# A change to a kernel

A Trainium2 kernel in raw Bass. Each change is traced through the code before it is run; then its result is given, and at the end why.

## The inputs

The reference program's inputs, by name, type and shape:

~~~text
x: float32 [12500, 256]
src: int32 [200000]
dst: int32 [200000]
L0_gnn_eps: float32 [1]
L0_gnn_W1: float32 [256, 512]
L0_gnn_b1: float32 [512]
L0_gnn_W2: float32 [512, 256]
L0_gnn_b2: float32 [256]
L0_gnn_gamma: float32 [256]
L0_gnn_beta: float32 [256]
L0_ffn_gate_w: float32 [256, 8]
L0_ffn_gate_b: float32 [8]
L0_ffn_w1: float32 [8, 256, 1024]
L0_ffn_b1: float32 [8, 1024]
L0_ffn_w2: float32 [8, 1024, 256]
L0_ffn_b2: float32 [8, 256]
~~~

## The kernel

This version passes the check below. Parts that the changes do not touch are left out, as marked.

~~~python
from contextlib import ExitStack
import numpy as np
import concourse.bass as bass
from concourse import mybir
ALU = mybir.AluOpType
ACT = mybir.ActivationFunctionType
AX = mybir.AxisListType
RMAX = bass.bass_isa.ReduceOp.max
F32 = mybir.dt.float32
F16 = mybir.dt.float16
I32 = mybir.dt.int32
U32 = mybir.dt.uint32
U8 = mybir.dt.uint8
P = 128
N = 12500
D = 256
NE = 200000
NX = 8
F = 1024
CAP = -(-5 * N // (4 * NX))
DK = D // P
# ... lines 22 to 24 left out
QT = 4
QN = QT * P
NQ = -(-N // QN)
NB = NQ * QT
ET = -(-NE // P)
EFULL = NE // P
ETAIL = NE - EFULL * P
GT = 8
RG = 4
NG = -(-ET // (GT * RG)) * RG
EP = NG * GT
PAD_DST = NB * P - QN + 255
SLOTS = QN * -(-CAP // QN)
# ... lines 38 to 44 stand in the diff
SKIP = float(1 << 24)
assert NQ % R5 == 0 and NG % RG == 0 and D == 2 * P and PAD_DST >= N
def walk(engine, stages, count, ring):
    def step(s):
        for stage, lag in stages:
            if 0 <= s - lag < count:
                stage(s - lag, (s - lag) % ring, (s - lag) // ring)
    for s in range(ring):
        step(s)
    with engine.Fori(1, count // ring - 1) as it:
        for j in range(ring):
            for stage, lag in stages:
                stage(it * ring + j - lag, (j - lag) % ring, it if j >= lag else it - 1)
    for s in range(count - ring, count + max(lag for _, lag in stages)):
        step(s)
def wait_count(engine, sem, value, register, step=1):
    if isinstance(value, int):
        engine.wait_ge(sem, value)
    else:
        engine.wait_ge(sem, register)
        engine.reg_add(register, register, step)
def counter(engine, name, start):
    register = engine.alloc_register(name)
    engine.reg_mov(register, start)
    return register
def at(q, n=1):
    return bass.ds(q * n, n)
def kernel_program(nc, x, src, dst, src_tail, dst_tail, eps, W1, b1, W2, b2, gamma, beta, gate_w, gate_b,
                   w1, xb1, w2, xb2, out):
    table = nc.dram_tensor("table", (NB * P, 2 * D), F16, kind="Internal").ap()
    buf = nc.dram_tensor("slot_rows", (NX * SLOTS, ROW), F32, kind="Internal").ap()
    with ExitStack() as whole:
        def keep(name, shape, dt):
            return whole.enter_context(nc.sbuf_tensor(name, shape, dt))
# ... lines 79 to 81 left out
        with ExitStack() as gnn:
            def hold(name, shape, dt):
                return gnn.enter_context(nc.sbuf_tensor(name, shape, dt))
            nodes = hold("nodes", [P, NQ, QT * D], F32)
            src_all = hold("src_all", [P, EP], I32)
            dst_all = hold("dst_all", [P, EP], F32)
            ctl = hold("ctl", [P, NG], I32)
            base = hold("base", [P, NB], F32)
            iota = hold("iota", [P, P], F16)
            stats = hold("stats", [P, DK, NQ * 6], F32)
# ... lines 92 to 97 left out
            stage_norm(nc, x, src, dst, src_tail, dst_tail, eps, W1, b1, W2, b2, gamma, beta, table,
                       ident, onesf, epsc, nodes, src_all, dst_all, ctl, base, iota, W1s, W2s, b1s, b2s, gam, bet)
            stage_edges(nc, table, buf, ident, nodes, src_all, dst_all, ctl, base, iota, stats, W1s, W2s, b1s, b2s)
            stage_route(nc, x, gate_w, gate_b, buf, out, ident, onesf, epsc, nodes, stats, gam, bet)
        stage_experts(nc, buf, w1, xb1, w2, xb2, out, ident)
def stage_norm(nc, x, src, dst, src_tail, dst_tail, eps, W1, b1, W2, b2, gamma, beta, table,
               ident, onesf, epsc, nodes, src_all, dst_all, ctl, base, iota, W1s, W2s, b1s, b2s, gam, bet):
    with ExitStack() as ctx:
        def sb(name, shape, dt):
            return ctx.enter_context(nc.sbuf_tensor(name, shape, dt))
        def sem(name):
            return ctx.enter_context(nc.semaphore(name))
        xin = sb("n_xin", [P, R5, QT, D], F32)
        pair = sb("n_pair", [P, R5, QT, 2 * D], F16)
        st = sb("n_st", [P, R5, QT, 6], F32)
        mv = sb("n_mv", [P, R5, QT, 2], F32)
        sd = sb("n_sd", [P, R5, QT], F32)
        off = sb("n_off", [P, R5, QT], F32)
        epsl = sb("n_epsl", [P, 1], F32)
        rsl = sb("n_rsl", [P, R5, QT], F32)
        selfs = sb("n_selfs", [P, 1], F32)
        epsb = sb("n_epsb", [P, 1], F32)
# ... lines 120 to 129 left out
        s_x = [sem(f"n_x{j}") for j in range(R5)]
        s_tab = [sem(f"n_tab{j}") for j in range(R5)]
        s_pad, s_src, s_dst, s_w, s_eps = sem("n_pad"), sem("n_src"), sem("n_dst"), sem("n_w"), sem("n_eps_in")
        s_self, s_epsc, s_const, s_id = sem("n_self"), sem("n_epsc"), sem("n_const"), sem("n_id")
        s_stat, s_var, s_std, s_rst, s_xn = sem("n_stat"), sem("n_var"), sem("n_std"), sem("n_rst"), sem("n_xn")
        s_hi, s_term, s_lo = sem("n_hi"), sem("n_term"), sem("n_lo")
        s_ext, s_all, s_rng = sem("n_ext_s"), sem("n_all"), sem("n_rng")
        with nc.Block() as block:
            @block.sync
            def _(sp):
                def load(q, j, rnd):
                    if not (isinstance(rnd, int) and rnd == 0):
                        sp.wait_ge(s_lo, q - R5 + 1)
                        sp.wait_ge(s_term, q - R5 + 1)
                    if isinstance(q, int) and q == NQ - 1:
                        sp.dma_start(xin[:, j, 0, :], x[q * QN:q * QN + P, :]).then_inc(s_x[j], 16)
                        sp.dma_start(xin[0:N - q * QN - P, j, 1, :], x[q * QN + P:N, :]).then_inc(s_x[j], 16)
                    else:
                        sp.dma_start(xin[:, j, :, :],
                                     x[at(q, QN), :].rearrange("(t p) d -> p t d", p=P)).then_inc(s_x[j], 16)
                def store(q, j, rnd):
                    sp.wait_ge(s_lo, q + 1)
                    sp.dma_start(table[at(q, QN), :].rearrange("(t p) d -> p t d", p=P),
                                 pair[:, j, :, :]).then_inc(s_tab[j], 16)
                sp.dma_start(epsb[:, :], eps.unsqueeze(0).broadcast_to((P, 1))).then_inc(s_eps, 16)
# ... lines 155 to 163 left out
                with sp.Fori(1, NQ // R5 - 1) as it:
                    for j in range(R5):
                        store(it * R5 + j - R5, j, it - 1)
                        load(it * R5 + j, j, it)
                for q in range(NQ - R5, NQ):
                    store(q - R5, q % R5, q // R5 - 1)
                    load(q, q % R5, q // R5)
                for q in range(NQ - R5, NQ):
                    store(q, q % R5, q // R5)
                for j in range(R5):
                    sp.wait_ge(s_tab[j], 16 * (NQ // R5))
                sp.wait_ge(s_src, 32)
            @block.gpsimd
# ... lines 177 to 183 stand in the diff
                nc.gpsimd.iota(base[:, :], pattern=[[P, NB]], base=0, channel_multiplier=0,
                               allow_small_or_imprecise_dtypes=True).then_inc(s_const, 1)
                nc.gpsimd.iota(iota[:, :], pattern=[[1, P]], base=0, channel_multiplier=0,
                               allow_small_or_imprecise_dtypes=True).then_inc(s_const, 1)
                pool.wait_ge(s_id, 1)
                nc.gpsimd.affine_select(out=ident[:, :], in_=ident[:, :], compare_op=ALU.not_equal, fill=1.0,
                                        base=0, pattern=[[-1, P]], channel_multiplier=1).then_inc(s_id, 1)
                def term(q, j, rnd):
                    wait_count(pool, s_xn, q + 1, normed)
                    nc.gpsimd.tensor_tensor(nodes[:, at(q), :].rearrange("p a b -> p (a b)"),
                                            xin[:, j, :, :].rearrange("p t d -> p (t d)"),
                                            selfs[:, 0:1].broadcast_to((P, QT * D)), ALU.mult).then_inc(s_term, 1)
                def extremes(q, j, rnd):
# ... lines 197 to 199 left out
                                                       ext[:, :, :].rearrange("p a g -> p (a g)"), P,
                                                       RMAX).then_inc(s_all, 1)
                normed = counter(pool, "n_normed", R5 + 1)
                pool.wait_ge(s_self, 1)
                walk(pool, [(term, 0), (extremes, 0)], NQ, R5)
                pool.wait_ge(s_id, 2)
                pool.wait_ge(s_const, 4)
            @block.scalar
            def _(act):
                act.dma_start(W1s[:, :, :], W1.rearrange("(k p) f -> p k f", p=P)).then_inc(s_w, 16)
                act.dma_start(W2s[:, :, :], W2.rearrange("(k p) f -> p k f", p=P)).then_inc(s_w, 16)
                with nc.allow_non_contiguous_dma(reason="small vectors"):
                    for tile, vector in ((b1s, b1), (b2s, b2), (gam, gamma), (bet, beta)):
# ... lines 213 to 219 stand in the diff
                    for t in range(QT):
                        ins = nc.scalar.activation(xin[:, j, t, :], xin[:, j, t, :], ACT.Identity,
                                                   bias=off[:, j, t:t + 1], scale=rsl[:, j, t:t + 1])
                    ins.then_inc(s_xn, 1)
# ... lines 224 to 238 stand in the diff
                    if isinstance(q, int) and q == NQ - 1:
                        dve.wait_ge(s_x[j], 16 * rnd + 32)
                    else:
                        dve.wait_ge(s_x[j], rnd * 16 + 16)
                    for t in range(QT):
                        ins = nc.vector.bn_stats(st[:, j, t, :], xin[:, j, t, :])
                    ins.then_inc(s_stat, 1)
                    wait_count(dve, s_stat, q + 1, stat_seen)
                    for t in range(QT):
                        ins = nc.vector.bn_aggr(mv[:, j, t, :], st[:, j, t, :])
                    ins.then_inc(s_var, 1)
                def norm(q, j, rnd):
                    dve.wait_ge(s_std, q + 1)
                    nc.vector.reciprocal(rsl[:, j, :], sd[:, j, :]).then_inc(s_rst, 1)
                    dve.wait_ge(s_rst, q * 2 + 1)
                    nc.vector.scalar_tensor_tensor(out=off[:, j, :], in0=mv[:, j, :, 0], scalar=-1.0,
# ... lines 255 to 263 stand in the diff
                    if q == 3:
                        dve.wait_ge(s_dst, 32)
                        nc.vector.tensor_copy(dst_all[:, :], dsti[:, :]).then_inc(s_rng, 1)
                        dve.wait_ge(s_rng, 1)
                        by_group = dst_all[:, :].rearrange("p (g t) -> p g t", t=GT)
                        nc.vector.tensor_reduce(low_of[:, :], by_group, AX.X, ALU.min).then_inc(s_ext, 1)
                        nc.vector.tensor_reduce(ext[:, 1, :], by_group, AX.X, ALU.max).then_inc(s_ext, 1)
                        dve.wait_ge(s_ext, 2)
                        nc.vector.tensor_scalar(ext[:, 0, :], low_of[:, :], -1.0, None, ALU.mult).then_inc(s_ext, 1)
                    if q == NQ - R5:
                        link = [1]
                        def then(ins):
# ... lines 276 to 279 left out
                        nc.vector.tensor_scalar(blki[:, 0, :], allx[:, 0, :], -1.0, None, ALU.mult).then_inc(s_rng, 1)
# ... lines 281 to 291 left out
                        then(nc.vector.tensor_scalar(packed[:, 0, :], blks[:, 1, :], 128.0, 128.0, ALU.mult, ALU.add))
                        then(nc.vector.scalar_tensor_tensor(out=packed[:, 1, :], in0=sfs[:, :], scalar=16384.0,
                                                            in1=packed[:, 0, :], op0=ALU.mult, op1=ALU.add))
                        nc.vector.tensor_tensor(ctl[:, :], packed[:, 1, :], blks[:, 0, :], ALU.add)
                walk(dve, [(stat, 0), (norm, 1), (low, 2), (ranges, 0)], NQ, R5)
def stage_edges(nc, table, buf, ident, nodes, src_all, dst_all, ctl, base, iota, stats, W1s, W2s, b1s, b2s):
    with ExitStack() as ctx:
        def sb(name, shape, dt):
            return ctx.enter_context(nc.sbuf_tensor(name, shape, dt))
        def psum(name, shape, dt):
            return ctx.enter_context(nc.psum_tensor(name, shape, dt))
        def sem(name):
            return ctx.enter_context(nc.semaphore(name))
# ... lines 305 to 313 stand in the diff
        zero = sb("e_zero", [P, ZR * ROW], F32)
        sums = psum("e_sums", [P, 2, 2 * D], F32)
        turned = psum("e_turned", [P, DK, QN], F32)
        up = psum("e_up", [P, 2, QN], F32)
        down = psum("e_down", [P, DK, QN], F32)
# ... lines 319 to 328 stand in the diff
            def _(sp):
                sp.wait_ge(s_zero, 1)
                with sp.Fori(0, NX * SLOTS // (P * ZR)) as c:
                    sp.wait_ge(s_got[0], c * (16 * GT) + 16 * GT)
                    sp.dma_start(buf[at(c, P * ZR), :].rearrange("(p r) d -> p (r d)", p=P),
                                 zero[:, :]).then_inc(s_zeroed, 16)
                sp.wait_ge(s_zeroed, 16 * (NX * SLOTS // (P * ZR)))
            @block.gpsimd
            def _(pool):
                free = pool.alloc_register("free")
                have = pool.alloc_register("have")
                pool.reg_mov(free, 1)
                pool.reg_mov(have, 1)
                nc.gpsimd.memset(zero[:, :], 0.0).then_inc(s_zero, 1)
                with pool.Fori(0, NG // RG) as it:
                    for r in range(RG):
                        pool.wait_ge(s_free, free)
                        pool.reg_add(free, free, 1)
                        nc.gpsimd.tensor_copy(idx[:, r, :], src_all[:, at(it * RG + r, GT)]).then_inc(s_idx, 1)
                        pool.wait_ge(s_idx, have)
                        pool.reg_add(have, have, 1)
                        for t in range(GT):
                            pool.indirect_dma_start(
                                got[:, r, t, :], None, table,
                                bass.IndirectOffsetOnAxis(ap=idx[:, r, t:t + 1], axis=0)).then_inc(s_got[r], 16)
            @block.tensor
            def _(pe):
# ... lines 356 to 370 stand in the diff
                            pe.wait_ge(s_mid, q * H1C + c - 1)
                        for k in range(DK):
                            ins = nc.tensor.matmul(up[:, c % 2, :], W1s[:, k, c * P:(c + 1) * P], hT[:, k, :],
                                                   start=(k == 0), stop=(k == DK - 1))
                        ins.then_inc(s_up, 1)
                    pe.wait_ge(s_mid, q * H1C + H1C)
                    for c in range(DK):
                        for k in range(H1C):
# ... lines 379 to 384 stand in the diff
                        first = pe.snap(word % 128)
                        end = pe.snap((word // 128) % 128)
                        whole = pe.snap(word // 16384)
                        pe.wait_ge(s_got[r], it * (16 * GT) + 16 * GT)
                        with pe.Fori(first, end):
                            half = pe.snap(turn) % 2
                            pe.wait_ge(s_hot, turn)
# ... lines 392 to 410 stand in the diff
                        nc.scalar.activation(mid[:, c, :], up[:, c % 2, :], ACT.Relu,
                                             bias=b1s[:, c:c + 1]).then_inc(s_mid, 1)
                    act.wait_ge(s_down, q + 1)
                    for c in range(DK):
                        nc.scalar.activation(
                            nodes[:, at(q), c * QN:(c + 1) * QN].rearrange("p a b -> p (a b)"), down[:, c, :],
                            ACT.Identity, bias=b2s[:, c:c + 1]).then_inc(s_h2, 1)
                with act.Fori(0, NQ) as q:
                    mlp(q)
            @block.vector
            def _(dve):
                turn = dve.alloc_register("turn")
                done = dve.alloc_register("done")
                last = dve.alloc_register("last")
# ... lines 425 to 442 stand in the diff
                with dve.Fori(0, NG // RG) as it:
                    for r in range(RG):
                        word = dve.value_load(ctl[0:1, at(it * RG + r)], min_val=0, max_val=1 << 20)
                        first = dve.snap(word % 128)
                        end = dve.snap((word // 128) % 128)
                        whole = dve.snap(word // 16384)
# ... lines 449 to 462 stand in the diff
                            half = dve.snap((dve.snap(turn) + 1) % 2)
# ... lines 464 to 491 stand in the diff
            return ctx.enter_context(nc.sbuf_tensor(name, shape, dt))
        def psum(name, shape, dt):
            return ctx.enter_context(nc.psum_tensor(name, shape, dt))
        def sem(name):
            return ctx.enter_context(nc.semaphore(name))
        bnv = sb("r_bnv", [P, DK, 2], F32)
        bns = sb("r_bns", [P, DK], F32)
        bnr = sb("r_bnr", [P, DK], F32)
        scale = sb("r_scale", [P, DK], F32)
        ms = sb("r_ms", [P, DK], F32)
        shift = sb("r_shift", [P, DK], F32)
        gw = sb("r_gw", [P, DK, NX], F32)
# ... lines 504 to 507 left out
        xin = sb("r_xin", [P, R5, QT, D], F32)
        row = sb("r_row", [P, R5, QT, ROW], F32)
        hbn = sb("r_hbn", [P, DK, QN], F32)
        xn = sb("r_xn", [P, QT, D], F32)
        xT = sb("r_xT", [P, DK, QN], F32)
        st = sb("r_st", [P, R5, QT, 6], F32)
        mv = sb("r_mv", [P, R5, QT, 2], F32)
        sd = sb("r_sd", [P, R5, QT], F32)
# ... lines 516 to 519 left out
        hot = sb("r_hot", [P, QT, NX], F32)
# ... lines 521 to 529 left out
        back = psum("r_back", [P, DK, QN], F32)
        logit = psum("r_logit", [P, QT, NX], F32)
        count = psum("r_count", [P, QT, NX], F32)
        s_gw, s_const, s_tri, s_rows, s_bn = sem("r_gw_s"), sem("r_const"), sem("r_tri_s"), sem("r_rows"), sem("r_bn")
        s_bnsd = sem("r_bnsd")
        s_x = [sem(f"r_x{j}") for j in range(R5)]
        s_out = [sem(f"r_out{j}") for j in range(R5)]
        s_scat = [sem(f"r_scat{j}") for j in range(R5)]
        s_hbn, s_turn, s_x2, s_var, s_std, s_rstd, s_xn, s_back, s_xT, s_logit = (
            sem("r_hbn_s"), sem("r_turn"), sem("r_x2_s"), sem("r_var"), sem("r_std"), sem("r_rstd"), sem("r_xn_s"),
            sem("r_back_s"), sem("r_xT_s"), sem("r_logit_s"))
        s_stat, s_hotv, s_hot, s_count, s_slotv, s_slot, s_node = (
            sem("r_stat"), sem("r_hotv"), sem("r_hot_s"), sem("r_count_s"), sem("r_slotv"), sem("r_slot_s"),
            sem("r_node_s"))
        with nc.Block() as block:
            @block.sync
            def _(sp):
                sp.dma_start(gw[:, :, :], gate_w.rearrange("(k p) e -> p k e", p=P)).then_inc(s_gw, 16)
                sp.dma_start(gb[:, :], gate_b.unsqueeze(0).broadcast_to((P, NX))).then_inc(s_gw, 16)
                def load(q, j, rnd):
                    if not (isinstance(rnd, int) and rnd == 0):
                        sp.wait_ge(s_x2, q - R5 + 1)
                    if isinstance(q, int) and q == NQ - 1:
                        sp.dma_start(xin[:, j, 0, :], x[q * QN:q * QN + P, :]).then_inc(s_x[j], 16)
                        sp.dma_start(xin[0:N - q * QN - P, j, 1, :], x[q * QN + P:N, :]).then_inc(s_x[j], 16)
                    else:
                        sp.dma_start(xin[:, j, :, :],
                                     x[at(q, QN), :].rearrange("(t p) d -> p t d", p=P)).then_inc(s_x[j], 16)
                def store(q, j, rnd):
                    sp.wait_ge(s_x2, q + 1)
                    if isinstance(q, int) and q == NQ - 1:
                        sp.dma_start(out[q * QN:q * QN + P, :], row[:, j, 0, 0:D]).then_inc(s_out[j], 16)
                        sp.dma_start(out[q * QN + P:N, :], row[0:N - q * QN - P, j, 1, 0:D]).then_inc(s_out[j], 16)
                    else:
                        sp.dma_start(out[at(q, QN), :].rearrange("(t p) d -> p t d", p=P),
                                     row[:, j, :, 0:D]).then_inc(s_out[j], 16)
                walk(sp, [(load, 0), (store, 3)], NQ, R5)
                for j in range(R5):
                    sp.wait_ge(s_out[j], 16 * (NQ // R5) + (16 if j == (NQ - 1) % R5 else 0))
            @block.gpsimd
            def _(pool):
                ready = counter(pool, "r_ready", R5 + 1)
                nc.gpsimd.memset(row[:, :, :, D + 3:D + 4], 0.0).then_inc(s_rows, 1)
                nc.gpsimd.memset(seen[:, :, :], 0.0).then_inc(s_const, 1)
                nc.gpsimd.iota(rev[:, :], pattern=[[-1, NX]], base=NX, channel_multiplier=0,
                               allow_small_or_imprecise_dtypes=True).then_inc(s_const, 1)
                nc.gpsimd.iota(node1[:, :], pattern=[[P, NB]], base=1, channel_multiplier=1,
                               allow_small_or_imprecise_dtypes=True).then_inc(s_const, 1)
                nc.gpsimd.affine_select(out=tri[:, :], in_=onesf[:, :], compare_op=ALU.is_ge, fill=0.0,
                                        base=0, pattern=[[1, P]], channel_multiplier=-1).then_inc(s_tri, 1)
                bound = pool.to_reg(NX * SLOTS - 1)
                def scatter(q, j, rnd):
                    wait_count(pool, s_slot, q + 1, ready)
                    for t in range(QT):
                        pool.indirect_dma_start(
                            buf, bass.IndirectOffsetOnAxis(ap=slots[:, j, t:t + 1], axis=0), row[:, j, t, :], None,
# ... lines 586 to 588 left out
                for j in range(R5):
                    pool.wait_ge(s_scat[j], 16 * QT * (NQ // R5))
            @block.tensor
            def _(pe):
                def turn(q, j, rnd):
# ... lines 594 to 600 left out
                    ins.then_inc(s_turn, 1)
# ... lines 602 to 610 left out
                def gate(q, j, rnd):
                    pe.wait_ge(s_xT, q + 1)
                    if not (isinstance(q, int) and q == 0):
                        pe.wait_ge(s_hot, q)
# ... lines 615 to 619 left out
                def counts(q, j, rnd):
                    pe.wait_ge(s_hot, q + 1)
# ... lines 622 to 630 left out
            def _(act):
                act.wait_ge(s_bn, 1)
                nc.scalar.activation(bns[:, :], bnv[:, :, 1], ACT.Sqrt, bias=epsc[:, 0:1]).then_inc(s_bnsd, 1)
                act.wait_ge(s_bn, 2)
                def norm(q, j, rnd):
                    if not (isinstance(q, int) and q == 0):
                        act.wait_ge(s_turn, q)
# ... lines 638 to 650 left out
                def std(q, j, rnd):
                    act.wait_ge(s_var, q + 1)
                    nc.scalar.activation(sd[:, j, :], mv[:, j, :, 1], ACT.Sqrt, bias=epsc[:, 0:1]).then_inc(s_std, 1)
                def columns(q, j, rnd):
# ... lines 655 to 657 left out
                    nc.scalar.activation(xT[:, :, :], back[:, :, :], ACT.Identity).then_inc(s_xT, 1)
                walk(act, [(columns, 3), (rows, 2), (norm, 0), (std, 1)], NQ, R5)
            @block.vector
            def _(dve):
# ... lines 662 to 667 left out
                nc.vector.tensor_tensor(scale[:, :], bnr[:, :], gam[:, :], ALU.mult).then_inc(s_node, 1)
                dve.wait_ge(s_node, 2)
                nc.vector.tensor_tensor(ms[:, :], bnv[:, :, 0], scale[:, :], ALU.mult).then_inc(s_node, 1)
                dve.wait_ge(s_node, 3)
                nc.vector.tensor_tensor(shift[:, :], bet[:, :], ms[:, :], ALU.subtract).then_inc(s_bn, 1)
# ... lines 673 to 676 left out
                def add(q, j, rnd):
                    dve.wait_ge(s_turn, q + 1)
# ... lines 679 to 685 left out
                    nc.vector.tensor_tensor(row[:, j, :, 0:D], turned[:, :, :], xin[:, j, :, :],
                                            ALU.add).then_inc(s_x2, 1)
# ... lines 688 to 690 left out
                    ins.then_inc(s_stat, 1)
                    wait_count(dve, s_stat, q + 1, stat_seen)
# ... lines 693 to 695 left out
                def norm(q, j, rnd):
                    dve.wait_ge(s_std, q + 1)
                    nc.vector.reciprocal(row[:, j, :, D], sd[:, j, :]).then_inc(s_rstd, 1)
# ... lines 699 to 702 left out
                def pick(q, j, rnd):
# ... lines 704 to 719 left out
                    nc.vector.tensor_tensor(hot[:, :, :], rev[:, :].unsqueeze(1).broadcast_to((P, QT, NX)),
                                            best[:, :].unsqueeze(2).broadcast_to((P, QT, NX)),
                                            ALU.is_equal).then_inc(s_hotv, 1)
# ... lines 723 to 725 left out
                    nc.vector.tensor_tensor(seen[:, QT, :], seen[:, QT - 1, :], hot[:, QT - 1, :],
                                            ALU.add).then_inc(s_hot, 1)
                def place(q, j, rnd):
# ... lines 729 to 733 left out
                    dve.wait_ge(s_hot, q + 1)
# ... lines 735 to 738 left out
                    nc.vector.tensor_scalar(over[:, :], pos[:, :], float(CAP), SKIP, ALU.is_gt,
                                            ALU.mult).then_inc(s_slotv, 1)
                    then(5, nc.vector.tensor_scalar(pad[:, :], node1[:, at(q, QT)], float(N), SKIP, ALU.is_gt,
                                                    ALU.mult))
                    nc.vector.tensor_scalar(row[:, j, :, D + 2], node1[:, at(q, QT)], 1.0, None,
                                            ALU.mult).then_inc(s_slotv, 1)
# ... lines 745 to 747 left out
                    nc.vector.tensor_tensor(slots[:, j, :], slot2[:, :], pad[:, :], ALU.add).then_inc(s_slot, 1)
                walk(dve, [(place, 4), (add, 1), (pick, 3), (norm, 1)], NQ, R5)
def stage_experts(nc, buf, w1, xb1, w2, xb2, out, ident):
    with ExitStack() as ctx:
        def sb(name, shape, dt):
            return ctx.enter_context(nc.sbuf_tensor(name, shape, dt))
        def psum(name, shape, dt):
            return ctx.enter_context(nc.psum_tensor(name, shape, dt))
        def sem(name):
            return ctx.enter_context(nc.semaphore(name))
        NS = NX * SG
        R8 = 2 * SG
        RR = 4
# ... lines 761 to 770 left out
        row = sb("x_row", [P, RR, QT, ROW], F32)
# ... lines 772 to 795 left out
        s_row = [sem(f"x_row{j}") for j in range(RR)]
        s_scat = [sem(f"x_scat{j}") for j in range(RR)]
        s_zero, s_first, s_groups, s_w, s_whi, s_split = (
            sem("x_zero"), sem("x_first"), sem("x_groups_s"), sem("x_w"), sem("x_whi"), sem("x_split"))
        s_xn, s_turn, s_xT, s_xlo, s_up, s_mid, s_mlo, s_down, s_exp, s_meta, s_yv, s_res = (
            sem("x_xn_s"), sem("x_turn"), sem("x_xT_s"), sem("x_xlo"), sem("x_up_s"), sem("x_mid_s"), sem("x_mlo"),
            sem("x_down_s"), sem("x_exp"), sem("x_meta"), sem("x_yv"), sem("x_res_s"))
# ... lines 803 to 821 left out
        with nc.Block() as block:
            @block.sync
            def _(sp):
# ... lines 825 to 833 left out
                def fetch(e, h):
                    sp.dma_start(w1f[:, :, :], w1[at(e), :, :].rearrange("a (k p) f -> p (a k) f", p=P)).then_inc(s_w, 16)
                    sp.dma_start(w2f[:, :, :], w2[at(e), :, :].rearrange("a (k p) d -> p (a k) d", p=P)).then_inc(s_w, 16)
                    with nc.allow_non_contiguous_dma(reason="small vector"):
                        sp.dma_start(b1f[:, :], xb1[at(e), :].rearrange("a (c p) -> p (a c)", p=P)).then_inc(s_w, 16)
                    sp.dma_start(b2s[:, h, :], xb2[at(e), :].broadcast_to((P, D))).then_inc(s_w, 16)
                def load(s, j, rnd):
                    if not (isinstance(s, int) and s < RR):
                        sp.wait_ge(s_res, s - RR + 1)
                    sp.dma_start(row[:, j % RR, :, :],
                                 buf[at(s, QN), :].rearrange("(t p) d -> p t d", p=P)).then_inc(s_row[j % RR], 16)
                with nc.allow_non_contiguous_dma(reason="one word of the first slot of each group"):
                    sp.dma_start(first_row[:, :, :], buf.rearrange("(e g n) d -> n e g d", g=SG, n=QN)[0:1, :, :, D + 2]
                                 ).then_inc(s_first, 16)
# ... lines 848 to 850 left out
            def _(pool):
# ... lines 852 to 855 left out
                def low_hidden(s, j, rnd):
                    def work():
                        if not (isinstance(s, int) and s < 2):
                            pool.wait_ge(s_down, s - 1)
                        for c in range(FC):
                            pool.wait_ge(s_mid, s * FC + c + 1)
                            nc.gpsimd.tensor_tensor(midl[:, j % 2, c, :], midf[:, c % MB, :], midh[:, j % 2, c, :],
                                                    ALU.subtract).then_inc(s_mlo, 1)
                    def skip():
                        if not (isinstance(s, int) and s == 0):
                            pool.wait_ge(s_mlo, s * FC)
                        pool.sem_inc(s_mlo, FC)
# ... lines 868 to 880 left out
            def _(pe):
# ... lines 882 to 884 left out
                def turn(s, j, rnd):
# ... lines 886 to 892 left out
                    ins.then_inc(s_turn, 1)
                def product_up(s, j, rnd):
                    h = j // SG
                    def work():
                        pe.wait_ge(s_split, expert(j, rnd) + 1)
                        pe.wait_ge(s_xlo, s + 1)
                        for c in range(FC):
                            cols = slice(c * P, (c + 1) * P)
                            if not (isinstance(s, int) and s == 0 and c < MB):
                                pe.wait_ge(s_mid, s * FC + c + 1 - MB)
# ... lines 903 to 906 left out
                            ins.then_inc(s_up, 1)
                    def skip():
                        if not (isinstance(s, int) and s == 0):
                            pe.wait_ge(s_up, s * FC)
                        pe.sem_inc(s_up, FC)
                    branch(ups, j, work, skip)
                def product_down(s, j, rnd):
                    h = j // SG
                    def work():
# ... lines 916 to 925 left out
                        ins.then_inc(s_down, 1)
                    def skip():
                        if not (isinstance(s, int) and s == 0):
                            pe.wait_ge(s_down, s)
                        pe.sem_inc(s_down, 1)
# ... lines 931 to 933 left out
            def _(act):
                take, branch = group_counts(act)
                mids = act.alloc_register("mids_word")
                def columns(s, j, rnd):
                    act.wait_ge(s_turn, s + 1)
                    if not (isinstance(s, int) and s < 2):
                        act.wait_ge(s_up, s * FC - FC)
                    nc.scalar.activation(xTh[:, j % 2, :, :], turned[:, :, :], ACT.Identity,
                                         scale=X_SCALE).then_inc(s_xT, 1)
                def expo(s, j, rnd):
# ... lines 944 to 946 left out
                    nc.scalar.activation(ex[:, :, :], row[:, j % RR, :, D + 4:ROW], ACT.Exp).then_inc(s_exp, 1)
                def hidden(s, j, rnd):
                    h = j // SG
                    def work():
                        if not (isinstance(s, int) and s < 2):
                            act.wait_ge(s_down, s - 1)
                        act.wait_ge(s_split, expert(j, rnd) + 1)
                        for c in range(FC):
                            act.wait_ge(s_up, s * FC + c + 1)
                            if not (isinstance(s, int) and s == 0 and c < MB):
                                act.wait_ge(s_mlo, s * FC + c + 1 - MB)
                            for m in (midf[:, c % MB, :], midh[:, j % 2, c, :]):
                                ins = nc.scalar.activation(m, up[:, c % MB, :], ACT.Relu, bias=b1s[:, h, c:c + 1],
                                                           scale=MID_SCALE / (X_SCALE * W_SCALE))
                            ins.then_inc(s_mid, 1)
                    def skip():
                        if not (isinstance(s, int) and s == 0):
                            act.wait_ge(s_mid, s * FC)
                        act.sem_inc(s_mid, FC)
                    branch(mids, j, work, skip)
                def split(s, j, rnd):
# ... lines 968 to 970 left out
                    if not (isinstance(s, int) and e == 1):
                        act.wait_ge(s_down, (e - 1) * SG)
# ... lines 973 to 981 left out
            def _(dve):
                dve.wait_ge(s_first, 16)
                nc.vector.tensor_scalar(taken[:, :, :], first_row[:, :, :], 0.5, None, ALU.is_gt).then_inc(s_groups, 1)
                dve.wait_ge(s_groups, 1)
                nc.vector.tensor_reduce(groups[:, :, :].rearrange("p a b -> p (a b)"), taken[:, :, :], AX.X,
                                        ALU.add).then_inc(s_groups, 1)
                dve.wait_ge(s_groups, 2)
                nc.vector.scalar_tensor_tensor(out=words[:, :], in0=groups[:, :, 1], scalar=8.0, in1=groups[:, :, 0],
                                               op0=ALU.mult, op1=ALU.add).then_inc(s_groups, 1)
                take, branch = group_counts(dve)
                ends = dve.alloc_register("ends_word")
                def norm(s, j, rnd):
                    dve.wait_ge(s_row[j % RR], landed(j, rnd) * 16)
                    if not (isinstance(s, int) and s == 0):
                        dve.wait_ge(s_turn, s)
# ... lines 997 to 1018 left out
                def meta(s, j, rnd):
# ... lines 1020 to 1022 left out
                    nc.vector.tensor_reduce(tot[:, :], ex[:, :, :], AX.X, ALU.add).then_inc(s_meta, 1)
                    nc.vector.tensor_scalar(gone[:, :], row[:, j % RR, :, D + 2], 0.5, SKIP, ALU.is_lt,
                                            ALU.mult).then_inc(s_meta, 1)
# ... lines 1026 to 1079 left out
    ins, aps = {}, {}
# ... lines 1081 to 1087 left out
~~~

## The check

Each version is built for the chip and then run in the instruction-level simulator with its race detector on. The run must end, and the outputs must be finite and agree with the reference within bounds. A version can fail by a data race, a semaphore race, a deadlock, NaN or inf, wrong values, a read of memory that it has not written, or a refusal by the build. The simulator fills memory that was never written with NaN and refuses most reads of bytes that still belong to an earlier tile.

## Change 1, to the kernel above

~~~diff
--- before.py
+++ after.py
@@ -38,7 +38,6 @@
 SG = SLOTS // QN
 ROW = D + 12
 R5 = 5
-LOW = 2048.0
 X_SCALE, W_SCALE, MID_SCALE = 2.0 ** 10, 2.0 ** 8, 2.0 ** 4
 EPS = 1e-5
 BIG = 3.4028234663852886e38
@@ -177,7 +176,7 @@
             def _(pool):
                 nc.gpsimd.memset(src_all[:, EFULL:EP], 0).then_inc(s_pad, 1)
                 nc.gpsimd.memset(dsti[:, EFULL:EP], PAD_DST).then_inc(s_pad, 1)
-                nc.gpsimd.memset(epsl[:, :], EPS / LOW**2).then_inc(s_epsc, 1)
+                nc.gpsimd.memset(epsl[:, :], EPS / X_SCALE**2).then_inc(s_epsc, 1)
                 nc.gpsimd.memset(epsc[:, :], EPS).then_inc(s_const, 1)
                 nc.gpsimd.memset(ident[:, :], 0.0).then_inc(s_id, 1)
                 nc.gpsimd.memset(onesf[:, :], 1.0).then_inc(s_const, 1)
@@ -213,7 +212,7 @@
                         act.dma_start(tile[:, :], vector.rearrange("(c p) -> p c", p=P)).then_inc(s_w, 16)
                 def std(q, j, rnd):
                     act.wait_ge(s_var, q + 1)
-                    nc.scalar.activation(sd[:, j, :], mv[:, j, :, 1], ACT.Sqrt, scale=1.0 / LOW**2,
+                    nc.scalar.activation(sd[:, j, :], mv[:, j, :, 1], ACT.Sqrt, scale=1.0 / X_SCALE**2,
                                          bias=epsl[:, 0:1]).then_inc(s_std, 1)
                 def parts(q, j, rnd):
                     act.wait_ge(s_rst, q * 2 + 2)
@@ -224,15 +223,14 @@
                     if not (isinstance(rnd, int) and rnd == 0):
                         act.wait_ge(s_tab[j], rnd * 16)
                     act.wait_ge(s_xn, q + 1)
-                    nc.scalar.activation(pair[:, j, :, 0:D], xin[:, j, :, :], ACT.Identity,
-                                         scale=1.0 / LOW).then_inc(s_hi, 1)
+                    nc.scalar.activation(pair[:, j, :, 0:D], xin[:, j, :, :], ACT.Identity).then_inc(s_hi, 1)
                 act.wait_ge(s_epsc, 1)
                 walk(act, [(std, 0), (parts, 1)], NQ, R5)
                 act.wait_ge(s_w, 96)
             @block.vector
             def _(dve):
                 dve.wait_ge(s_eps, 16)
-                nc.vector.tensor_scalar(selfs[:, :], epsb[:, :], 1.0, 1.0 / LOW, ALU.add,
+                nc.vector.tensor_scalar(selfs[:, :], epsb[:, :], 1.0, 1.0 / X_SCALE, ALU.add,
                                         ALU.mult).then_inc(s_self, 1)
                 stat_seen = counter(dve, "n_stat_seen", R5 + 1)
                 def stat(q, j, rnd):
@@ -255,9 +253,8 @@
                                                    in1=rsl[:, j, :], op0=ALU.mult, op1=ALU.mult).then_inc(s_rst, 1)
                 def low(q, j, rnd):
                     dve.wait_ge(s_hi, q + 1)
-                    nc.vector.scalar_tensor_tensor(
-                        out=pair[:, j, :, D:2 * D], in0=pair[:, j, :, 0:D], scalar=-LOW, in1=xin[:, j, :, :],
-                        op0=ALU.mult, op1=ALU.add).then_inc(s_lo, 1)
+                    nc.vector.tensor_tensor(pair[:, j, :, D:2 * D], xin[:, j, :, :], pair[:, j, :, 0:D],
+                                            ALU.subtract).then_inc(s_lo, 1)
                 def ranges(q, j, rnd):
                     if not isinstance(q, int):
                         return
@@ -305,9 +302,7 @@
         ZR = 8
         got = sb("e_got", [P, RG, GT, 2 * D], F16)
         idx = sb("e_idx", [P, RG, GT], I32)
-        rel = sb("e_rel", [P, GT], F16)
         hot = sb("e_hot", [P, 2, GT, P], F16)
-        part = sb("e_part", [P, D], F32)
         hrow = sb("e_hrow", [P, QT, D], F32)
         hT = sb("e_hT", [P, DK, QN], F32)
         mid = sb("e_mid", [P, H1C, QN], F32)
@@ -319,10 +314,10 @@
         s_flush = sem("e_flush")
         s_free, s_idx, s_zero, s_zeroed = sem("e_free"), sem("e_idx_s"), sem("e_zero_s"), sem("e_zeroed")
         s_got = [sem(f"e_got{r}") for r in range(RG)]
-        s_rel, s_hot, s_sum, s_part, s_add = sem("e_rel_s"), sem("e_hot_s"), sem("e_sum"), sem("e_part_s"), sem("e_add")
-        s_hrow, s_turn, s_hT, s_up, s_mid, s_down, s_h2, s_stat = (
+        s_hot, s_sum, s_add = sem("e_hot_s"), sem("e_sum"), sem("e_add")
+        s_hrow, s_turn, s_hT, s_up, s_mid, s_down, s_h2 = (
             sem("e_hrow_s"), sem("e_turn"), sem("e_hT_s"), sem("e_up_s"), sem("e_mid_s"), sem("e_down_s"),
-            sem("e_h2"), sem("e_stat"))
+            sem("e_h2"))
         blocks_of = nodes[:, :, :].rearrange("p q (t d) -> p (q t) d", d=D)
         with nc.Block() as block:
             @block.sync
@@ -356,15 +351,19 @@
                 turn = pe.alloc_register("turn")
                 done = pe.alloc_register("done")
                 pe.reg_mov(turn, 1)
+                made = pe.alloc_register("made")
                 pe.reg_mov(done, 0)
+                pe.reg_mov(made, 0)
                 pe.sem_inc(s_free, RG)
-                def mlp(q):
+                pe.sem_inc(s_turn, 1)
+                def transposes(q):
                     pe.wait_ge(s_hrow, q + 1)
                     for k in range(DK):
                         for t in range(QT):
                             ins = nc.tensor.transpose(turned[:, k, t * P:(t + 1) * P],
                                                       hrow[:, t, k * P:(k + 1) * P], ident[:, :])
                     ins.then_inc(s_turn, 1)
+                def products(q):
                     pe.wait_ge(s_hT, q + 1)
                     for c in range(H1C):
                         if c >= 2:
@@ -379,6 +378,9 @@
                             ins = nc.tensor.matmul(down[:, c, :], W2s[:, k, c * P:(c + 1) * P], mid[:, k, :],
                                                    start=(k == 0), stop=(k == H1C - 1))
                     ins.then_inc(s_down, 1)
+                def quad(number):
+                    return nc.s_assert_within(number, 0, NQ - 1,
+                                              skip_runtime_bounds_check_because="stage_norm packs it")
                 with pe.Fori(0, NG // RG) as it:
                     for r in range(RG):
                         word = pe.value_load(ctl[0:1, at(it * RG + r)], min_val=0, max_val=1 << 20)
@@ -392,19 +394,26 @@
                             pe.wait_ge(s_add, turn)
                             pe.reg_add(turn, turn, 1)
                             for t in range(GT):
-                                ins = nc.tensor.matmul(sums[:, half, :], hot[:, half, t, :], got[:, r, t, :],
-                                                       start=(t == 0), stop=(t == GT - 1))
+                                for part in range(2):
+                                    ins = nc.tensor.matmul(sums[:, half, 0:D], hot[:, half, t, :],
+                                                           got[:, r, t, part * D:(part + 1) * D],
+                                                           start=(t == 0 and part == 0),
+                                                           stop=(t == GT - 1 and part == 1))
                             ins.then_inc(s_sum, 1)
                         pe.wait_ge(s_sum, turn)
                         pe.sem_inc(s_free, 1)
                         with pe.If(pe.snap(done) < whole):
-                            with pe.Fori(done, whole) as quad_no:
-                                mlp(nc.s_assert_within(quad_no, 0, NQ - 1, skip_runtime_bounds_check_because="stage_norm packs it"))
+                            with pe.Fori(done, whole) as number:
+                                with pe.If(number > 0):
+                                    products(quad(pe.snap(made)))
+                                    pe.reg_add(made, made, 1)
+                                transposes(quad(number))
                         pe.reg_mov(done, whole)
+                products(NQ - 1)
             @block.scalar
             def _(act):
                 def mlp(q):
-                    act.wait_ge(s_turn, q + 1)
+                    act.wait_ge(s_turn, q + 2)
                     nc.scalar.activation(hT[:, :, :], turned[:, :, :], ACT.Identity).then_inc(s_hT, 1)
                     for c in range(H1C):
                         act.wait_ge(s_up, q * H1C + c + 1)
@@ -425,18 +434,25 @@
                 flushed = dve.alloc_register("flushed")
                 dve.reg_mov(turn, 1)
                 dve.reg_mov(done, 0)
+                measured = dve.alloc_register("measured")
                 dve.reg_mov(last, 0)
+                dve.reg_mov(measured, 0)
                 dve.reg_mov(flushed, 1)
-                nc.vector.memset(sums[:, :, :], 0.0).then_inc(s_sum, 1)
+                nc.vector.memset(sums[:, :, 0:D], 0.0).then_inc(s_sum, 1)
                 dve.wait_ge(s_sum, 1)
                 dve.sem_inc(s_add, 1)
-                def add_sums(half, b, s_first, s_second, first_count):
+                def add_sums(half, b):
                     row = blocks_of[:, b, :].rearrange("p a d -> p (a d)")
-                    nc.vector.scalar_tensor_tensor(
-                        out=part[:, :], in0=sums[:, half, D:2 * D], scalar=1.0 / LOW, in1=row,
-                        op0=ALU.mult, op1=ALU.add).then_inc(s_first, 1)
-                    dve.wait_ge(s_first, first_count)
-                    return nc.vector.tensor_tensor(row, sums[:, half, 0:D], part[:, :], ALU.add).then_inc(s_second, 1)
+                    return nc.vector.scalar_tensor_tensor(out=row, in0=sums[:, half, 0:D], scalar=1.0 / X_SCALE,
+                                                          in1=row, op0=ALU.mult, op1=ALU.add)
+                def batch_stats(q, width=QN):
+                    dve.wait_ge(s_h2, q * DK + DK)
+                    for c in range(DK):
+                        nc.vector.bn_stats(stats[:, c, at(q, 6)], nodes[:, at(q), c * QN:c * QN + width].rearrange(
+                            "p a b -> p (a b)"))
+                def quad(number):
+                    return nc.s_assert_within(number, 0, NQ - 1,
+                                              skip_runtime_bounds_check_because="stage_norm packs it")
                 def block_no(register):
                     return at(nc.s_assert_within(dve.snap(register), 0, NB - 1,
                                                  skip_runtime_bounds_check_because="stage_norm packs it"))
@@ -449,14 +465,14 @@
                         with dve.Fori(first, end) as number:
                             half, other = dve.snap(dve.snap(turn) % 2), dve.snap((dve.snap(turn) + 1) % 2)
                             b, before = block_no(number), block_no(last)
-                            nc.vector.tensor_scalar(rel[:, :], dst_all[:, at(it * RG + r, GT)], base[:, b],
-                                                    None, ALU.subtract).then_inc(s_rel, 1)
-                            dve.wait_ge(s_rel, turn)
-                            nc.vector.tensor_tensor(
-                                hot[:, half, :, :], iota[:, :].unsqueeze(1).broadcast_to((P, GT, P)),
-                                rel[:, :].unsqueeze(2).broadcast_to((P, GT, P)), ALU.is_equal).then_inc(s_hot, 1)
+                            nc.vector.scalar_tensor_tensor(
+                                out=hot[:, half, :, :],
+                                in0=dst_all[:, at(it * RG + r, GT)].unsqueeze(2).broadcast_to((P, GT, P)),
+                                scalar=base[:, b], in1=iota[:, :].unsqueeze(1).broadcast_to((P, GT, P)),
+                                op0=ALU.subtract, op1=ALU.is_equal).then_inc(s_hot, 1)
                             dve.wait_ge(s_sum, turn)
-                            add_sums(other, before, s_part, s_add, turn)
+                            dve.wait_ge(s_add, turn)
+                            add_sums(other, before).then_inc(s_add, 1)
                             dve.reg_mov(last, number)
                             dve.reg_add(turn, turn, 1)
                         with dve.If(dve.snap(done) < whole):
@@ -464,28 +480,24 @@
                             before = block_no(last)
                             dve.wait_ge(s_sum, turn)
                             dve.wait_ge(s_add, turn)
-                            add_sums(half, before, s_flush, s_flush, flushed)
-                            dve.reg_add(flushed, flushed, 1)
+                            add_sums(half, before).then_inc(s_flush, 1)
                             dve.wait_ge(s_flush, flushed)
                             dve.reg_add(flushed, flushed, 1)
+                            nc.vector.memset(sums[:, :, 0:D], 0.0).then_inc(s_flush, 1)
                             with dve.Fori(done, whole) as number:
-                                q = nc.s_assert_within(number, 0, NQ - 1,
-                                                       skip_runtime_bounds_check_because="stage_norm packs it")
+                                q = quad(number)
+                                dve.wait_ge(s_turn, q + 1)
                                 nc.vector.tensor_scalar(hrow[:, :, :].rearrange("p t d -> p (t d)"),
                                                         nodes[:, at(q), :].rearrange("p a b -> p (a b)"),
                                                         1.0, None, ALU.mult).then_inc(s_hrow, 1)
-                                dve.wait_ge(s_turn, q + 1)
-                            nc.vector.memset(sums[:, :, :], 0.0)
+                                with dve.If(number > 1):
+                                    batch_stats(quad(dve.snap(measured)))
+                                    dve.reg_add(measured, measured, 1)
+                            dve.wait_ge(s_flush, flushed)
+                            dve.reg_add(flushed, flushed, 1)
                         dve.reg_mov(done, whole)
-                with dve.Fori(0, NQ - 1) as q:
-                    dve.wait_ge(s_h2, q * DK + DK)
-                    for c in range(DK):
-                        nc.vector.bn_stats(stats[:, c, at(q, 6)],
-                                           nodes[:, at(q), c * QN:(c + 1) * QN].rearrange("p a b -> p (a b)"))
-                dve.wait_ge(s_h2, NQ * DK)
-                for c in range(DK):
-                    nc.vector.bn_stats(stats[:, c, (NQ - 1) * 6:NQ * 6],
-                                       nodes[:, NQ - 1, c * QN:c * QN + N - (NQ - 1) * QN])
+                batch_stats(NQ - 2)
+                batch_stats(NQ - 1, N - (NQ - 1) * QN)
 def stage_route(nc, x, gate_w, gate_b, buf, out, ident, onesf, epsc, nodes, stats, gam, bet):
     with ExitStack() as ctx:
         def sb(name, shape, dt):
~~~

### Trace

1. The diff, in order.
- `LOW` (2048) goes. `epsl`, the `std` scale and `selfs` use `X_SCALE` (1024).
- `hi` loses its scale, and `low` becomes a `tensor_tensor` subtract into `pair[..., D:2D]`.
- `rel`, `part`, `s_rel`, `s_part` and `s_stat` go.
- PE: new `made`, `sem_inc(s_turn, 1)`, and `mlp` is split into `transposes` and `products`. The edge matmuls put both parts into `sums[:, half, 0:D]`. A last `products(NQ - 1)` is added.
- ACT waits `s_turn >= q + 2`.
- DVE: new `measured`, memsets of `0:D`, a single-instruction `add_sums`, a fused `hot`, an earlier memset in the flush, and `batch_stats` in the quad loop plus two after it.

2. Scale. `sd = sqrt(var/2^20 + eps/2^20) = std/1024`, so `rsl = 1024/std` and `xin` holds 1024·xn. A row of D = 256 values normalises to at most about 16, so `hi` is at most about 16384, inside fp16. `lo = xin - hi` is at most 8 in size. `selfs = (1+eps)/1024` brings the self term back, and `add_sums` multiplies by `1.0 / X_SCALE`. Both parts now carry the same scale, so one accumulator holds hi + lo. Do stale rows at q = 24 overflow? They hold earlier 1024·xn values, variance near 2^20, and are normalised again: finite.

3. `low` reads `xin` and `pair` hi after `s_hi >= q + 1`, and `s_hi` itself follows `s_xn`. Its operands are SBUF, all starting at partition 0. Load still waits for `s_lo` and `s_term`. Closed.

4. Edge matmul. Each turn has 16 matmuls, with `start` only at t = 0, part = 0 and `stop` only at t = 7, part = 1. `sums` is [P, 2, 512] fp32, one 2 KiB bank per half. The Trainium skill's PSUM page says the first matmul clears written bits over the bank and later ones accumulate where the bit is set, so all 16 add up. Columns D:2D are no longer written or read. fp32 rounding over about 16 nonzero addends costs a few parts in 10^7, the same order as the fp32 products downstream.

5. Fused `hot`. In0 is `dst_all` fp32 [P,8] broadcast to [P,8,128], the scalar is `base[:, b]` [P,1] fp32, and in1 is `iota` fp16. (dst - base) == iota is exact for integers below 12800. Is `hot[half]` free? At turn n PE's turn n-2 must have ended. DVE waited `s_sum >= n-1` in its turn n-1, and PE raises `s_sum` to k+1 after turn k, so turn n-2 is done. At n = 1 and 2 the half is unused before.

6. The add. Turn 1: half 1, other 0, `s_sum` = 1 from the memset and `s_add` = 1. It adds the zero half and raises `s_add` to 2. Turn 2: waits `s_sum >= 2` (PE turn 1 done) and `s_add >= 2` (previous row update done), then reads half 1. PE at turn 2 overwrites half 0 only after `s_add >= 2`. The removed `s_part` wait ordered only `part`. The remaining read-after-write on `row` is closed by the new `wait_ge(s_add, turn)`. The instruction has one PSUM input and one SBUF input, which is legal, and its output matches in1 element for element.

7. Flush. After turn n, `turn` = n+1. `s_sum >= n+1` and `s_add >= n+1` say that PE and the last add have finished. The pending half is added (`s_flush` 1), waited with `flushed` = 1, then the memset raises it to 2, waited with `flushed` = 2 at the end of the `If`. The next flush uses 3 and 4. Can PE write `sums` during the memset? Its turn n+1 needs `s_hot >= n+1`, issued by DVE after that wait. In between PE touches only `turned`, `up` and `down`, which are other banks. Closed.

8. Does the next turn's add of zeros to block `last` hit a quad already handed to ACT? That depends on how `whole` is formed, in left-out lines. `last`, first, end and whole are untouched by the diff. The old text had the same unsynchronised zero add after handing over quads, and ACT's writes of a quad did not come later there than here. The printed change does not open it.

9. `s_turn`. PE's early increment makes it 1, and transposes(q) makes it q+2. DVE before `hrow(q)` waits q+1: at q = 0 that is met by the early increment, at q = 5 by transposes(4), so the overwrite of `hrow` follows its last reader. ACT waits q+2, so transposes(q). All increments come from PE in program order, the first before any transpose, so no wait has two candidates.

10. `turned`. Is transposes(q) ordered after ACT's read for q-1? Before it, with number > 0, `products(made)` with made = q-1 waits `s_hT >= q`, which is that read's own increment. At number = 0 nothing was there. `hT(q)` is rewritten after ACT has waited for all `s_up` of q-1. For `down`, products(q) begins after `s_hT >= q+1`, behind the h2 activations of q-1 on ACT, whose queue the skill calls strict FIFO.

11. Counts. `number` runs 0..24. `products` runs at 1..24 with made 0..23, then `products(24)`. On DVE `batch_stats` runs at 2..24 with measured 0..22, then 23, then 24 with width 12500 - 12288 = 212. Every column of `stats` is written once.

12. Deadlock? At number = q DVE waits for `s_h2` of q-2. Its own wait for transposes(q-1) has already passed, and PE ran products(q-2) before those transposes. ACT needs only PE for q-2. At q = 2: transposes(1) follows products(0), so `s_h2` reaches 2. At the end, 23 is produced while PE handles 24, and 24 by the trailing call, which needs only `s_hT >= 25`. No cycle appears.

13. Nodes sharing. ACT writes h2(q) into `nodes[q]` after transposes(q), which follow `hrow(q)`'s read. `batch_stats(q)` reads after `s_h2 >= 2q+2`, both halves written. Later DVE adds go to the open quad, apart from the case left in step 8.

14. Names. The printed lines use no `LOW`, `rel`, `part` or `s_stat` of this stage any more. Left-out lines cannot be checked. `made` and `measured` are snapped before being incremented, and both start at 0. SBUF use only shrinks.

15. Forecast: no failure follows from the printed lines. The riskiest new access is transposes(q) overwriting `turned` while ACT may still read it, closed by `pe.wait_ge(s_hT, q + 1)` inside the preceding `products`. What remains is the unseen formation of `whole` and the builder's view of the nested `If`.

Verdict before the run: it passes the check (chance of passing: 84 in 100).

### Result

The version passed the check.

## Why change 1 passed

A near version failed with a data race:

~~~text
RaceCondition: Single-core race (core 0)
READ(e_sums) without proper synchronization with prior op WRITE(e_sums) which is DVE instruction #389, but this READ is only synchronized with DVE instructions through #388.
Prior Instruction I-2442 : DVE Memset out=[dt.float32@e_sums_set:[[1024, 128], [512, 2], [1, 256]]] mode=Const constant=0 
[cut]
~~~

From that version to this one:

~~~diff
--- before.py
+++ after.py
@@ -484,5 +484,5 @@
                             dve.wait_ge(s_flush, flushed)
                             dve.reg_add(flushed, flushed, 1)
-                            nc.vector.memset(sums[:, :, 0:D], 0.0)
+                            nc.vector.memset(sums[:, :, 0:D], 0.0).then_inc(s_flush, 1)
                             with dve.Fori(done, whole) as number:
                                 q = quad(number)
@@ -494,4 +494,6 @@
                                     batch_stats(quad(dve.snap(measured)))
                                     dve.reg_add(measured, measured, 1)
+                            dve.wait_ge(s_flush, flushed)
+                            dve.reg_add(flushed, flushed, 1)
                         dve.reg_mov(done, whole)
                 batch_stats(NQ - 2)
~~~

The easiest place to break is the flush in `stage_edges`. `nc.vector.memset(sums[:, :, 0:D], 0.0)` clears both halves, and the next turn's `add_sums(other, before)` reads one of them on the same engine.

Before the change that memset carried no increment either. The next turn's `dve.wait_ge(s_rel, turn)` protected it: `s_rel` was raised by a later instruction of the same queue. The change removes that wait when it fuses `hot`. The two waits left before the add, on `s_sum` and `s_add` at `turn`, were already met before the memset, by the same waits at the head of the flush. `s_turn >= q + 1` is raised by transposes that precede this `hrow`. None of them covers the memset.

The version holds because the memset now has `.then_inc(s_flush, 1)` and `dve.wait_ge(s_flush, flushed)` closes the `If`. The counts alternate: 1 for the add and 2 for the memset, then 3 and 4.

The near version lacks exactly those lines. Its message names the `e_sums` write as DVE instruction #389, a Memset, with the read synchronized only through #388. The reader is not named; it is likely the next turn's `add_sums`. The rule comes from the message, and the Trainium skill's VectorE page agrees: the DRAIN does not make a same-engine read-after-write safe.

On a chip. No chip run of this version is shown, and a pass in the simulator leaves that open.

The trace in hindsight. Step 7 decided it: it counted `s_flush` 1, then 2, with the wait at the end of the `If`. Yet it tested only PE's writes against the memset, not the DVE read that the near version's message reports, and the removed `s_rel` wait was never examined.

Step 6: "The removed `s_part` wait ordered only `part`" is false. It also put the first instruction's read of `row` before the second's write of `row`.

Step 4: "about 16 nonzero addends" is low. 200000 / 12500 is 16 edges per node on average, each adding hi and lo, so about 32.

Step 12: the trailing `products(NQ - 1)` does not need only `s_hT >= 25`. It also waits on `s_mid`, which ACT raises from that call's own `s_up` increments, so the conclusion of no cycle stands.

Step 15 named `turned` as the riskiest access; the near run points to `sums`.

Step 8 rested on left-out lines; the pass settles it for the simulator's run only.

To carry over. When fusing two Vector instructions removes a wait, list every earlier write on that engine which that wait also covered, such as a memset without an increment. Check that another completion wait now stands before the first read.
